# A change to a kernel

A Trainium2 kernel in raw Bass. Each change is traced through the code before it is run; then its result is given, and at the end why.

## The inputs

From the reference program:

~~~python
kernel_name = 'mk_flamingo_gated_d2_seqx_r8_6de8d7'
~~~

The reference program's inputs, by name, type and shape:

~~~text
x: float32 [16, 128, 256]
ctx_2048: float32 [16, 128, 256]
mask_Bx1x2048_fk1: float32 [16, 1, 256]
g_xattn: float32 [2]
g_ffn: float32 [2]
L0_xattn_time_decay: float32 [256]
L0_xattn_time_first: float32 [256]
L0_ffn_gate_w: float32 [704, 256]
L0_ffn_up_w: float32 [704, 256]
L0_ffn_down_w: float32 [256, 704]
L0_ffn_gate_s: float32 [704]
L0_ffn_up_s: float32 [704]
L0_ffn_down_s: float32 [256]
L1_xattn_Wq: float32 [128, 128]
L1_xattn_bq: float32 [128]
L1_xattn_Wk: float32 [128, 128]
L1_xattn_bk: float32 [128]
L1_xattn_Wv: float32 [128, 128]
L1_xattn_bv: float32 [128]
L1_ffn_Wg: float32 [256, 8]
L1_ffn_W1: float32 [8, 256, 352]
L1_ffn_W3: float32 [8, 256, 352]
L1_ffn_W2: float32 [8, 352, 256]
L1_ffn_sw1: float32 [256, 352]
L1_ffn_sw3: float32 [256, 352]
L1_ffn_sw2: float32 [352, 256]
~~~

## The kernel

This version passes the check below. Parts that the changes do not touch are left out, as marked.

~~~python
from contextlib import ExitStack
import concourse.bass as bass
from concourse import mybir
fp32 = mybir.dt.float32
bf16 = mybir.dt.bfloat16
u32 = mybir.dt.uint32
ALU = mybir.AluOpType
ACT = mybir.ActivationFunctionType
AX = mybir.AxisListType
P = 128
B, C = 16, 256
NG, GB = 4, 4
# ... lines 13 to 15 left out
HEADS, HD = 16, 8
T = 256
# ... lines 18 to 22 left out
EPS = 1e-5
MASK_Q, MASK_K, ONES = 48, 48, 54
STACK = 60
Q_PART = (0, 0, 0, 1, 1, 2)
K_PART = (0, 1, 2, 0, 1, 0)
def width(i, n):
    return min(P, n - i * P)
class Chain:
    def __init__(self, eng, sem, start=0):
        self.eng, self.sem, self.start, self.n = eng, sem, start, 0
    def do(self, ins):
        ins.then_inc(self.sem, 1)
        self.n += 1
        return self.n
    def wait(self, n=None):
        self.eng.wait_ge(self.sem, self.start + (self.n if n is None else n))
# ... lines 39 to 45 stand in the diff
    dispatched = nc.dram_tensor("dispatched", [SLOTS + B * P, C], fp32).ap()
    expert_out = nc.dram_tensor("expert_out", [SLOTS, C], fp32).ap()
    xt = x.rearrange("b p c -> p b c")
    ct = ctx.rearrange("b p c -> p b c")
    ot = out.rearrange("b p c -> p b c")
    with ExitStack() as keep:
        def sb(name, shape, dt=fp32, where=keep):
            return where.enter_context(nc.sbuf_tensor(name, shape, dt))
        def sem(name, where=keep):
            return where.enter_context(nc.semaphore(name))
        psum = keep.enter_context(nc.psum_tensor("psum", [P, 8 * 512], fp32))
        bank = [psum[:, i * 512:(i + 1) * 512] for i in range(8)]
        X = sb("X", [P, B, C])
# ... lines 59 to 61 left out
        stats = sb("stats", [P, GB, 6])
        mv = sb("mv", [P, GB, 2])
        veps = sb("veps", [P, GB])
        rstd = sb("rstd", [P, GB])
# ... lines 66 to 75 left out
        zeros = sb("zeros", [P, 2 * C])
        s_late = sem("s_late")
        s_alone = {e: sem(f"s_alone_{e}") for e in ("sp", "dve", "pe")}
        def alone(eng):
            eng.sem_inc(s_alone[{nc.sync: "sp", nc.vector: "dve", nc.tensor: "pe"}[eng]], 1)
        def layer_norm_steps(ch, src, dst, n, s_var, s_rstd, nth):
            for i in range(n):
                last = ch.do(ch.eng.bn_stats(stats[:, i, :], src(i)))
            ch.wait(last)
            alone(ch.eng)
            for i in range(n):
                last = ch.eng.bn_aggr(mv[:, i, :], stats[:, i, :])
                if i < n - 1:
                    ch.do(last)
            ch.do(last)
            ch.wait()
            ch.eng.tensor_scalar(veps[:, 0:n], mv[:, 0:n, 1], EPS, None, ALU.add).then_inc(s_var, 1)
            ch.eng.wait_ge(s_rstd, nth)
            for i in range(n):
                last = ch.eng.tensor_scalar(dst(i), src(i), mv[:, i, 0:1], rstd[:, i:i + 1],
                                            ALU.subtract, ALU.mult)
                if i < n - 1:
                    ch.do(last)
            return last
        LN_STEPS = lambda n: n + n + n - 1
        def power_step(eng, n, s_var, s_rstd, nth):
            eng.wait_ge(s_var, nth)
            eng.tensor_tensor(rstd[:, 0:n], veps[:, 0:n], neghalf[:, 0:n], ALU.pow).then_inc(s_rstd, 1)
        with ExitStack() as part:
            def sbp(name, shape, dt=fp32):
                return sb(name, shape, dt, part)
            def semp(name):
                return sem(name, part)
            at_one = []
            def primed(name):
                at_one.append(semp(name))
                return at_one[-1]
# ... lines 113 to 324 left out
            with nc.Block() as block:
                @block.sync
                def _(sp):
# ... lines 328 to 349 left out
                def _(act):
# ... lines 351 to 382 left out
                def _(pool):
# ... lines 384 to 406 left out
                def _(pe):
# ... lines 408 to 431 left out
                def _(dve):
# ... lines 433 to 457 left out
                    for r in range(3):
                        mch.wait()
                        mch.do(dve.tensor_copy(mparts[:, :, r, :], mtmp[:, :, :]))
                        if r < 2:
                            mch.wait()
                            mch.do(dve.tensor_tensor(mtmp[:, :, :], mtmp[:, :, :], mparts[:, :, r, :], ALU.subtract))
                    mch.wait()
# ... lines 465 to 470 left out
                    mch.wait()
# ... lines 472 to 474 left out
                    dve.tensor_tensor(dw[:, 0:NI - 1, :], dw[:, 0:NI - 1, :],
                                      dsb[:, :].unsqueeze(1).broadcast_to([P, NI - 1, C]), ALU.mult).then_inc(s_dv0, 1)
                    dve.tensor_tensor(dw[0:m, NI - 1, :], dw[0:m, NI - 1, :], dsb[0:m, :], ALU.mult).then_inc(s_dv0, 1)
# ... lines 478 to 482 left out
                    before = 4 + ch.n
                    with dve.Fori(0, NG - 1) as g:
# ... lines 485 to 497 left out
                        assert ch.n == CH1
                    ch = Chain(dve, s_dvech, before + CH1 * (NG - 1))
# ... lines 500 to 504 left out
            with nc.Block() as block:
                @block.sync
                def _(sp):
# ... lines 508 to 510 left out
                    for a in range(SLOTS // P // 2):
                        sp.dma_start(dz[a], zeros[:, :]).then_inc(s_mst, 16)
                    sp.wait_ge(s_mst, 16 * (2 + SLOTS // P // 2))
                @block.scalar
                def _(act):
                    act.wait_ge(s_late, 16 * 7)
        def store_x():
            with nc.Block() as block:
                @block.sync
                def _(sp):
                    with ExitStack() as st:
                        s_o = sem("s_store", st)
                        sp.dma_start(ot, X[:, :, :]).then_inc(s_o, 16)
                        sp.wait_ge(s_o, 16)
        if stop_after == 1:
            store_x()
            return
        with ExitStack() as part:
            def sbp(name, shape, dt=fp32):
# ... lines 530 to 539 stand in the diff
            VP = sbp("VP", [P, NS, 2, HEADS, 32])
            CX = sbp("CX", [P, NS, T])
# ... lines 542 to 548 stand in the diff
            NP = sbp("NP", [2 * HEADS, 3, P], bf16)
            PT = sbp("PT", [P, 2, 2, 4, T])
            AV = sbp("AV", [P, 2, T])
            RD = sbp("RD", [P, 2, 4, 4])
            YA = sbp("YA", [P, 2, P])
            a_init = semp("a_init")
            a_ones = semp("a_ones")
            a_cx = [semp(f"a_cx{k}") for k in range(NS)]
            a_qa = [semp(f"a_qa{k}") for k in range(NS)]
            a_mx = [semp(f"a_mx{k}") for k in range(NS)]
            a_dve = semp("a_dve")
            a_pool = semp("a_pool")
            a_var = semp("a_var")
            a_rstd = semp("a_rstd")
# ... lines 563 to 569 stand in the diff
            a_vf = semp("a_vf")
            a_vp = semp("a_vp")
            a_s = semp("a_s")
            a_red = semp("a_red")
# ... lines 574 to 704 stand in the diff
                        .rearrange("p j (i r) -> p j i r", r=9)[:, :, :, 0:8]
                    ch.do(dve.tensor_tensor(dst[:, :, 0:3, :], src,
                                            RD[:, tt, :, 0:3].unsqueeze(3).broadcast_to([P, 4, 3, 8]), ALU.mult))
                dst = YA[:, :, :].rearrange("p t (j i d) -> p t j i d", j=4, i=4)[:, :, :, 3, :]
# ... lines 709 to 754 stand in the diff
                        dst = VP[:, k, st, :, :].rearrange("p (j i) c -> p j i c", i=4)[:, :, i, lo:lo + 8]
                        src = VF[:, st, :].rearrange("p (j i d) -> p j i d", j=4, i=4)[:, :, i, :]
# ... lines 757 to 798 stand in the diff
                sp.wait_ge(a_mscr, 16 * (b + 1))
# ... lines 800 to 829 stand in the diff
                    for k in range(GB):
# ... lines 831 to 853 stand in the diff
                    pool.memset(QA[:, :, :, :].rearrange("p s h t -> p (s h t)").bitcast(fp32), 0.0).then_inc(a_init, 1)
                    pch.do(pool.memset(VP[:, :, :, :, :], 0.0))
                    pch.wait()
                    for i in range(4):
                        c = 9 * i + 8 if i < 3 else 8
                        pch.do(pool.memset(VP[:, :, :, :, :].rearrange("p s a (j i) c -> p (s a) j i c", i=4)[:, :, :, i, c], 1.0))
# ... lines 860 to 970 stand in the diff
        with ExitStack() as part:
            def sbp(name, shape, dt=fp32):
                return sb(name, shape, dt, part)
            def semp(name):
                return sem(name, part)
            at_one = []
            def primed(name):
                at_one.append(semp(name))
                return at_one[-1]
# ... lines 980 to 1057 left out
            with nc.Block() as block:
                @block.sync
                def _(sp):
# ... lines 1061 to 1097 left out
                def _(pool):
# ... lines 1099 to 1124 left out
                def _(act):
# ... lines 1126 to 1162 left out
                def _(pe):
# ... lines 1164 to 1243 left out
                def _(dve):
# ... lines 1245 to 1278 left out
                    ch.wait()
                    ch.do(dve.tensor_tensor(flat2(POS), flat2(INC), flat2(TOT), ALU.subtract))
                    ch.wait()
                    ch.do(dve.tensor_tensor(flat2(POS), flat2(POS), bank[4][:, 0:NE * B], ALU.add))
                    ch.wait()
                    ch.do(dve.tensor_tensor(key[:], OH[:], POS[:].rearrange("p e b -> p b e"), ALU.mult))
                    ch.wait()
                    ch.do(dve.tensor_reduce(pos[:], key[:], axis=AX.X, op=ALU.add))
                    ch.wait()
                    ch.do(dve.tensor_scalar(keepm[:], pos[:], float(CAP), None, ALU.is_lt))
                    ch.do(dve.tensor_scalar(flat[:], kmax[:], -float(CAP), float(SLOTS), ALU.mult, ALU.add))
                    ch.wait()
                    ch.do(dve.tensor_tensor(flat[:], flat[:], pos[:], ALU.add))
                    ch.wait()
                    ch.do(dve.tensor_tensor(flat[:], flat[:], tokf[:], ALU.subtract))
                    ch.wait()
                    ch.do(dve.tensor_tensor(flat[:], flat[:], keepm[:], ALU.mult))
                    ch.wait()
                    ch.do(dve.tensor_tensor(flat[:], flat[:], tokf[:], ALU.add))
                    ch.wait()
                    dve.tensor_copy(flat_u[:], flat[:]).then_inc(m_flat, 1)
                    ch.do(dve.tensor_scalar(fromf[:], flat[:], float(SLOTS - 1), None, ALU.min))
                    ch.wait()
                    dve.tensor_copy(from_u[:], fromf[:]).then_inc(m_flat, 1)
                    ch.do(dve.tensor_tensor(gate[:], gate[:], keepm[:], ALU.mult))
                    ch.wait()
                    dve.tensor_scalar(gate[:], gate[:], tg[:, 3:4], None, ALU.mult).then_inc(m_flat, 1)
                    before = LN_STEPS(GB) * NG + ch.n
                    with dve.Fori(0, NG) as g:
                        ch = Chain(dve, m_dve, before + NH * g)
                        for i in range(NH):
# ... lines 1310 to 1312 left out
                            ch.do(dve.scalar_tensor_tensor(out=H1[0:m, s, :], in0=TH[0:m, s, :], scalar=1.0,
                                                           in1=bank[2 * s][0:m, :], op0=ALU.add, op1=ALU.mult))
                            if i == 0:
                                dve.wait_ge(m_dn, 1 + 2 * g)
                            ch.wait()
                            dve.scalar_tensor_tensor(out=HS[0:m, i, :], in0=H1[0:m, s, :], scalar=0.5,
                                                     in1=bank[2 * s + 1][0:m, :], op0=ALU.mult, op1=ALU.mult).then_inc(m_h, 1)
                        for k in range(2):
                            dve.wait_ge(m_dn, 1 + 2 * g + k + 1)
                            xs = X[:, bass.ds(GB * g + 2 * k, 2), :].rearrange("p b c -> p (b c)")
                            dve.scalar_tensor_tensor(out=xs, in0=bank[6 + k], scalar=tg[:, 3:4], in1=xs,
                                                     op0=ALU.mult, op1=ALU.add).then_inc(m_xs, 1)
                    before += NH * NG
                    with dve.Fori(0, NE // 2) as e2:
                        ch = Chain(dve, m_dve, before + 2 * NH * e2)
                        for s in range(2):
                            e = 2 * e2 + s
                            for i in range(NH):
                                m = width(i, EH)
                                dve.wait_ge(e_th, NH * e + i + 1)
                                ch.do(dve.scalar_tensor_tensor(out=H1[0:m, i % 2, 0:CAP], in0=TH[0:m, i % 2, 0:CAP], scalar=1.0,
                                                               in1=bank[i][0:m, 0:CAP], op0=ALU.add, op1=ALU.mult))
                                if i == 0:
                                    dve.wait_ge(e_dn, 1 + e)
                                ch.wait()
                                dve.scalar_tensor_tensor(out=HE[0:m, i, :], in0=H1[0:m, i % 2, 0:CAP], scalar=0.5,
                                                         in1=bank[i][0:m, CAP:2 * CAP], op0=ALU.mult, op1=ALU.mult).then_inc(e_h, 1)
                    dve.wait_ge(m_xs, 1 + 2 * NG)
                    dve.wait_ge(m_flat, 3)
                    for t in range(B):
                        dve.wait_ge(m_gath[t // GB], 16 * GB)
                        dve.scalar_tensor_tensor(out=X[:, t, :], in0=GT_[:, t, :], scalar=gate[:, t:t + 1], in1=X[:, t, :],
                                                 op0=ALU.mult, op1=ALU.add).then_inc(m_out, 1)
def kernel(**inputs):
    import numpy as _np
    import concourse.bacc as _bacc
    from concourse import mybir as _mybir
# ... lines 1350 to 1363 stand in the diff
    }
    nc = _bacc.Bacc("TRN2", target_bir_lowering=False, num_devices=1)
    arrays, args = {}, []
    for name, v in laid.items():
        arrays[f"in_{name}"] = _np.ascontiguousarray(v)
        args.append(nc.dram_tensor(f"in_{name}", v.shape, _mybir.dt.from_np(v.dtype), kind="ExternalInput").ap())
    args.append(nc.dram_tensor("out_x", (B, P, C), fp32, kind="ExternalOutput").ap())
    flamingo_kernel(nc, *args)
    r = _run(nc, [arrays], core_ids=[0])
    return r.results[0]["out_x"]
~~~

## The check

Each version is built for the chip and then run in the instruction-level simulator with its race detector on. The run must end, and the outputs must be finite and agree with the reference within bounds. A version can fail by a data race, a semaphore race, a deadlock, NaN or inf, wrong values, a read of memory that it has not written, or a refusal by the build. The simulator fills memory that was never written with NaN and refuses most reads of bytes that still belong to an earlier tile.

## Change 1, to the kernel above

~~~diff
--- before.py
+++ after.py
@@ -39,7 +39,7 @@
 def flamingo_kernel(nc, x, ctx, mask, g_xattn, g_ffn, time_decay, time_first, gate_wT, up_wT, down_wT,
                     gate_s, up_s, down_s, wqT, bq, wkT, bk, wvT, bv, Wg, W1, W3, W2, sw1, sw3, sw2, out,
                     stop_after=9):
-    stack_scr = nc.dram_tensor("stack_scr", [2, 3, P, 2 * T], bf16).ap()
+    stack_scr = nc.dram_tensor("stack_scr", [2, 6, P, T], bf16).ap()
     max_scr = nc.dram_tensor("max_scr", [2, 3, 2 * HEADS, P], bf16).ap()
     qrow_scr = nc.dram_tensor("qrow_scr", [B, 12, T], bf16).ap()
     krow_scr = nc.dram_tensor("krow_scr", [B, 12, T], bf16).ap()
@@ -530,10 +530,6 @@
                 return sb(name, shape, dt, part)
             def semp(name):
                 return sem(name, part)
-            at_one = []
-            def primed(name):
-                at_one.append(semp(name))
-                return at_one[-1]
             NS = GB
             QA = sbp("QA", [P, NS, HEADS, T], bf16)
             KA = sbp("KA", [P, NS, HEADS, T], bf16)
@@ -542,7 +538,7 @@
             MB = sbp("MB", [P, NS, T])
             Z3 = sbp("Z3", [P, T])
             QK = sbp("QK", [P, 2 * T])
-            PARTS = sbp("PARTS", [P, 3, 2 * T], bf16)
+            PARTS = sbp("PARTS", [P, 6, T], bf16)
             VF = sbp("VF", [P, 2, P])
             MX = sbp("MX", [P, 2, HEADS, 2])
             NM = sbp("NM", [2 * HEADS, P])
@@ -563,7 +559,8 @@
             a_z3 = semp("a_z3")
             a_proj = semp("a_proj")
             a_qk = semp("a_qk")
-            a_split = semp("a_split")
+            a_part = semp("a_part")
+            a_rest = semp("a_rest")
             a_scr = semp("a_scr")
             a_mscr = semp("a_mscr")
             a_vps = semp("a_vps")
@@ -574,131 +571,138 @@
             a_mxT = semp("a_mxT")
             a_nm = semp("a_nm")
             a_np = semp("a_np")
-            a_st = primed("a_st")
+            a_st = semp("a_st")
             a_exp = semp("a_exp")
-            a_pv = primed("a_pv")
-            a_av = primed("a_av")
-            a_yT = primed("a_yT")
+            a_pv = semp("a_pv")
+            a_av = semp("a_av")
+            a_yT = semp("a_yT")
             a_ya = semp("a_ya")
-            a_yo = primed("a_yo")
-            a_x3 = primed("a_x3")
+            a_yo = semp("a_yo")
+            a_x3 = semp("a_x3")
             SBK = [bank[0], bank[1]]
             TBK = [psum[:, 2 * 512:4 * 512], psum[:, 4 * 512:6 * 512]]
             PVB, MISC = bank[6], bank[7]
-            AHEAD_S, AHEAD_Q = 2, 3
+            AHEAD_S, AHEAD_V, AHEAD_Q = 2, 3, 4
+            SLOTS8 = 8
+            TURN = 6
             def xb(b):
                 return X[:, bass.ds(b, 1), :].rearrange("p b c -> p (b c)")
             def at(g, k, ahead):
                 return g + (k + ahead) // GB, (k + ahead) % GB
-            def pe_proj(pe, g, k, misc_free):
-                b = GB * g + k
-                misc_free()
-                pe.wait_ge(a_z3, b + 1)
+            def later(count):
+                return not isinstance(count, int) or count > 0
+            def pe_proj(pe, g, k):
+                pe.wait_ge(a_z3, GB * g + k + 1)
                 pe.wait_ge(a_cx[k], 32 * (g + 1))
                 pe.matmul(MISC[:, 0:T], wq[:], Z3[:], start=True, stop=True)
                 pe.matmul(MISC[:, T:2 * T], wk[:], CX[:, k, :], start=True, stop=True).then_inc(a_proj, 1)
-            def pe_v(pe, g, k):
-                b = GB * g + k
-                pe.wait_ge(a_qk, 2 * b + 2)
+            def pe_v(pe, k):
                 for st in range(2):
                     last = pe.matmul(MISC[:, st * P:(st + 1) * P], CX[:, k, st * P:(st + 1) * P], wv[:],
                                      start=True, stop=True)
                 last.then_inc(a_vps, 1)
-            def pe_scores(pe, g, k, heads, first=False):
+            def pe_scores(pe, g, k, p):
                 b = GB * g + k
-                for h in heads:
-                    if h == 0:
-                        pe.wait_ge(a_qa[k], 16 * N_FILL * (g + 1))
-                    if not (first and h < 2):
+                if p == 0:
+                    pe.wait_ge(a_qa[k], 16 * N_FILL * (g + 1))
+                for h in (2 * p, 2 * p + 1):
+                    if later(HEADS * b + h - 1):
                         pe.wait_ge(a_red, HEADS * b + h - 1)
                     for tt in range(2):
                         last = pe.matmul(SBK[h % 2][:, tt * T:(tt + 1) * T], QA[:, k, h, tt * P:(tt + 1) * P],
                                          KA[:, k, h, :], start=True, stop=True)
                     last.then_inc(a_s, 1)
-            def pe_mxT(pe, g, k, misc_free):
-                misc_free()
+            def pe_mxT(pe, g, k):
                 pe.wait_ge(a_red, HEADS * (GB * g + k + 1))
                 pe.transpose(MISC[0:2 * HEADS, 0:P], MX[:, k % 2, :, :].rearrange("p h t -> p (h t)"),
                              ident[:]).then_inc(a_mxT, 1)
-            def pe_scoresT(pe, g, k, i, first=False):
+            def pe_scoresT(pe, g, k, i, st):
+                n = 8 * (GB * g + k) + 2 * i + st
+                if i == 0 and st == 0:
+                    pe.wait_ge(a_mx[k], 16 * (g + 1))
+                if later(n - 1):
+                    pe.wait_ge(a_exp, n - 1)
+                for j in range(4):
+                    h = 4 * j + i
+                    last = pe.matmul(TBK[st][:, j * T:(j + 1) * T],
+                                     KA[:, k, h, st * P:(st + 1) * P], QA[:, k, h, :], start=True, stop=True)
+                last.then_inc(a_st, 1)
+            def pe_pv(pe, g, k, i, st):
                 b = GB * g + k
-                if i == 0:
-                    pe.wait_ge(a_mx[k], 16 * (g + 1))
-                for st in range(2):
-                    n = 8 * b + 2 * i + st
-                    if not (first and 2 * i + st < 2):
-                        pe.wait_ge(a_exp, n - 1)
-                    for j in range(4):
-                        h = 4 * j + i
-                        last = pe.matmul(TBK[st][:, j * T:(j + 1) * T],
-                                         KA[:, k, h, st * P:(st + 1) * P], QA[:, k, h, :], start=True, stop=True)
-                    last.then_inc(a_st, 1)
-            def pe_pv(pe, g, k, i):
-                b = GB * g + k
-                if i == 0:
+                if i == 0 and st == 0:
                     pe.wait_ge(a_vp, b + 1)
-                    pe.wait_ge(a_av, 1 + b)
+                    if later(b):
+                        pe.wait_ge(a_av, b)
                 grp = 0 if i < 3 else 1
-                for st in range(2):
-                    pe.wait_ge(a_exp, 8 * b + 2 * i + st + 1)
-                    for j in range(4):
-                        last = pe.matmul(PVB[32 * j:32 * j + 32, grp * T:(grp + 1) * T],
-                                         VP[:, k, st, 4 * j + i, :], PT[:, i % 2, st, j, :],
-                                         start=(i in (0, 3) and st == 0), stop=(i in (2, 3) and st == 1))
+                pe.wait_ge(a_exp, 8 * b + 2 * i + st + 1)
+                for j in range(4):
+                    last = pe.matmul(PVB[32 * j:32 * j + 32, grp * T:(grp + 1) * T],
+                                     VP[:, k, st, 4 * j + i, :], PT[:, i % 2, st, j, :],
+                                     start=(i in (0, 3) and st == 0), stop=(i in (2, 3) and st == 1))
                 last.then_inc(a_pv, 1)
-            def pe_yT(pe, b, misc_free):
-                misc_free()
-                pe.wait_ge(a_av, 1 + b + 1)
+            def pe_yT(pe, b):
+                pe.wait_ge(a_av, b + 1)
                 for tt in range(2):
                     for grp in range(2):
                         last = pe.transpose(MISC[:, (2 * tt + grp) * P:(2 * tt + grp + 1) * P],
                                             AV[:, grp, tt * P:(tt + 1) * P], ident[:])
                 last.then_inc(a_yT, 1)
-            def pe_yo(pe, b, misc_free):
-                misc_free()
+            def pe_yo(pe, b):
                 pe.wait_ge(a_ya, b + 1)
                 for tt in range(2):
                     last = pe.transpose(MISC[:, tt * P:(tt + 1) * P], YA[:, tt, :], ident[:])
                 last.then_inc(a_yo, 1)
-            def dve_ln3(dve, ch, b):
-                dve.wait_ge(a_proj, b)
-                layer_norm_steps(ch, lambda i: xb(b), lambda i: Z3[:], 1, a_var, a_rstd, b + 1).then_inc(a_z3, 1)
+            def dve_stats(dve, ch, b):
+                ch.do(dve.bn_stats(stats[:, 0, :], xb(b)))
+                ch.wait()
+                alone(dve)
+                ch.do(dve.bn_aggr(mv[:, 0, :], stats[:, 0, :]))
+                ch.wait()
+                dve.tensor_scalar(veps[:, 0:1], mv[:, 0:1, 1], EPS, None, ALU.add).then_inc(a_var, 1)
+            def dve_z3(dve, b):
+                dve.wait_ge(a_rstd, b + 1)
+                if later(b):
+                    dve.wait_ge(a_proj, b)
+                dve.tensor_scalar(Z3[:], xb(b), mv[:, 0, 0:1], rstd[:, 0:1], ALU.subtract, ALU.mult).then_inc(a_z3, 1)
             def dve_qk(dve, g, k):
                 b = GB * g + k
                 dve.wait_ge(a_proj, b + 1)
-                dve.wait_ge(a_split, b)
+                dve.wait_ge(a_cx[k], 32 * (g + 1))
+                if later(b):
+                    dve.wait_ge(a_rest, 2 * b)
                 for c in range(2):
                     dve.scalar_tensor_tensor(out=QK[:, c * T:(c + 1) * T], in0=MISC[:, c * T:(c + 1) * T],
                                              scalar=bqk[:, c:c + 1], in1=MB[:, k, :], op0=ALU.add,
                                              op1=ALU.mult).then_inc(a_qk, 1)
             def dve_vf(dve, b):
                 dve.wait_ge(a_vps, b + 1)
-                dve.wait_ge(a_vp, b)
+                if later(b):
+                    dve.wait_ge(a_vp, b)
                 dve.tensor_tensor(VF[:, :, :], MISC[:, 0:T].rearrange("p (s c) -> p s c", s=2),
                                   bvb[:, :].unsqueeze(1).broadcast_to([P, 2, P]), ALU.add).then_inc(a_vf, 1)
-            def dve_reduce(dve, g, k, heads, first=False):
+            def dve_reduce(dve, g, k, h):
                 b, par = GB * g + k, k % 2
-                if heads[0] == 0 and not first:
+                if h == 0 and later(b - 1):
                     dve.wait_ge(a_mxT, b - 1)
-                for h in heads:
-                    dve.wait_ge(a_s, HEADS * b + h + 1)
-                    dve.tensor_reduce(MX[:, par, h, :], SBK[h % 2][:, :].rearrange("p (a s) -> p a s", a=2),
-                                      axis=AX.X, op=ALU.max).then_inc(a_red, 1)
-            def dve_y(dve, ch, b):
-                dve.wait_ge(a_yT, 1 + b + 1)
-                yt = MISC[:, :].rearrange("p (t g c) -> p t g c", t=2, g=2)
+                dve.wait_ge(a_s, HEADS * b + h + 1)
+                dve.tensor_reduce(MX[:, par, h, :], SBK[h % 2][:, :].rearrange("p (a s) -> p a s", a=2),
+                                  axis=AX.X, op=ALU.max).then_inc(a_red, 1)
+            yt = MISC[:, :].rearrange("p (t g c) -> p t g c", t=2, g=2)
+            def dve_sums(dve, ch, b):
+                dve.wait_ge(a_yT, b + 1)
                 den_a = yt[:, :, 0, :].rearrange("p t (j r) -> p t j r", j=4)[:, :, :, 0:27]\
                     .rearrange("p t j (i r) -> p t j i r", r=9)[:, :, :, :, 8]
                 den_b = yt[:, :, 1, :].rearrange("p t (j r) -> p t j r", j=4)[:, :, :, 8]
                 ch.do(dve.reciprocal(RD[:, :, :, 3], den_b))
                 for tt in range(2):
                     ch.do(dve.reciprocal(RD[:, tt, :, 0:3], den_a[:, tt]))
+            def dve_factors(dve, ch, b):
                 ch.wait()
                 for tt in range(2):
                     rd = RD[:, tt, :, :].rearrange("p j i -> p (j i)")
                     ch.do(dve.tensor_scalar(rd, rd, maskT[:, tt, bass.ds(b, 1)], tg[:, 1:2], ALU.mult, ALU.mult))
+            def dve_y(dve, ch, b):
                 ch.wait()
-                dve.wait_ge(a_yo, 1 + b)
                 for tt in range(2):
                     dst = YA[:, tt, :].rearrange("p (j i d) -> p j i d", j=4, i=4)
                     src = yt[:, tt, 0, :].rearrange("p (j r) -> p j r", j=4)[:, :, 0:27]\
@@ -709,46 +713,43 @@
                 src = yt[:, :, 1, :].rearrange("p t (j r) -> p t j r", j=4)[:, :, :, 0:8]
                 dve.tensor_tensor(dst, src, RD[:, :, :, 3].unsqueeze(3).broadcast_to([P, 2, 4, 8]), ALU.mult)\
                     .then_inc(a_ya, 1)
-            Y_STEPS = 7
             def dve_x3(dve, b):
-                dve.wait_ge(a_yo, 1 + b + 1)
+                dve.wait_ge(a_yo, b + 1)
                 dve.tensor_tensor(xb(b), xb(b), MISC[:, 0:T], ALU.add).then_inc(a_x3, 1)
+            def part_of(r):
+                return PARTS[:, r:6 - r:5 - 2 * r, :]
+            QK2 = QK[:, :].rearrange("p (c t) -> p c t", c=2)
+            def act_part(act, b, r):
+                if r == 0:
+                    act.wait_ge(a_qk, 2 * b + 2)
+                    if later(b):
+                        act.wait_ge(a_scr, 16 * b)
+                else:
+                    act.wait_ge(a_rest, 2 * b + 1)
+                act.activation(part_of(r), QK2, ACT.Copy).then_inc(a_part, 1)
             def act_nm(act, b):
                 act.wait_ge(a_mxT, b + 1)
-                act.wait_ge(a_np, b)
+                if later(b):
+                    act.wait_ge(a_np, b)
                 act.activation(NM[:], MISC[0:2 * HEADS, 0:P], ACT.Copy, scale=-1.0).then_inc(a_nm, 1)
-            def act_exp(act, g, k, i, first=False):
-                b = GB * g + k
-                for st in range(2):
-                    act.wait_ge(a_st, 1 + 8 * b + 2 * i + st + 1)
-                    if st == 0 and not first:
-                        act.wait_ge(a_pv, 1 + 4 * b + i - 1)
-                    act.activation(PT[:, i % 2, st, :, :].rearrange("p j t -> p (j t)"), TBK[st], ACT.Exp)\
-                        .then_inc(a_exp, 1)
+            def act_exp(act, g, k, i, st):
+                n = 8 * (GB * g + k) + 2 * i + st
+                act.wait_ge(a_st, n + 1)
+                if later(n - 3):
+                    act.wait_ge(a_pv, n - 3)
+                act.activation(PT[:, i % 2, st, :, :].rearrange("p j t -> p (j t)"), TBK[st], ACT.Exp)\
+                    .then_inc(a_exp, 1)
             def act_av(act, b):
-                act.wait_ge(a_pv, 1 + 4 * b + 4)
-                act.wait_ge(a_yT, 1 + b)
+                act.wait_ge(a_pv, 8 * b + 8)
                 act.activation(AV[:, :, :].rearrange("p a t -> p (a t)"), PVB[:, :], ACT.Copy).then_inc(a_av, 1)
-            def split(pool, pch, src, nil, parts):
-                for r in range(2):
-                    if r > 0:
-                        pch.wait()
-                    pch.do(pool.tensor_tensor(parts(r), src, nil, ALU.add))
-                    pch.wait()
-                    last = pool.tensor_tensor(src if r == 0 else parts(2), src, parts(r), ALU.subtract)
-                    if r == 0:
-                        pch.do(last)
-                return last
-            SPLIT_STEPS = 3
-            def pool_split(pool, pch, b):
-                pool.wait_ge(a_qk, 2 * b + 2)
-                pool.wait_ge(a_scr, 16 * b)
-                split(pool, pch, QK[:], zeros[:], lambda r: PARTS[:, r, :]).then_inc(a_split, 1)
-            def pool_vp(pool, g, k, first=False):
+            def pool_rest(pool, b, r):
+                pool.wait_ge(a_part, 2 * b + r + 1)
+                pool.tensor_tensor(QK2 if r == 0 else part_of(2), QK2, part_of(r), ALU.subtract).then_inc(a_rest, 1)
+            def pool_vp(pool, g, k):
                 b = GB * g + k
                 pool.wait_ge(a_vf, b + 1)
-                if not first:
-                    pool.wait_ge(a_pv, 1 + 4 * (b - 3))
+                if later(b - 3):
+                    pool.wait_ge(a_pv, 8 * (b - 3))
                 for st in range(2):
                     for i in range(4):
                         lo = 9 * i if i < 3 else 0
@@ -757,42 +758,53 @@
                         last = pool.tensor_tensor(dst, src, maskT[:, st, bass.ds(b, 1)].unsqueeze(2)
                                                   .broadcast_to([P, 4, 8]), ALU.mult)
                 last.then_inc(a_vp, 1)
-            def pool_np(pool, pch, g, k):
-                pool.wait_ge(a_nm, GB * g + k + 1)
-                pool.wait_ge(a_mscr, 16 * (GB * g + k))
-                split(pool, pch, NM[:], zeros[0:2 * HEADS, 0:P], lambda r: NP[:, r, :]).then_inc(a_np, 1)
-            N_FILL = 14
+            def pool_np(pool, pch, b):
+                pool.wait_ge(a_nm, b + 1)
+                if later(b):
+                    pool.wait_ge(a_mscr, 16 * b)
+                nil = zeros[0:2 * HEADS, 0:P]
+                for r in range(2):
+                    if r > 0:
+                        pch.wait()
+                    pch.do(pool.tensor_tensor(NP[:, r, :], NM[:], nil, ALU.add))
+                    pch.wait()
+                    last = pool.tensor_tensor(NM[:] if r == 0 else NP[:, 2, :], NM[:], NP[:, r, :], ALU.subtract)
+                    if r == 0:
+                        pch.do(last)
+                last.then_inc(a_np, 1)
+            NP_STEPS = 3
+            N_FILL = 8
             def sp_ctx(sp, g, k):
                 sp.dma_start(CX[:, k, :], ctx[bass.ds(GB * g + k, 1), :, :].rearrange("b p c -> (b p) c")).then_inc(a_cx[k], 16)
                 sp.dma_start(MB[:, k, :], mask[bass.ds(GB * g + k, 1), :].broadcast_to([P, T])).then_inc(a_cx[k], 16)
-            def sp_fill(sp, g, k, first=False):
+            def sp_fill(sp, g, k):
                 b = GB * g + k
-                if not first:
-                    sp.wait_ge(a_st, 1 + 8 * (b - 3))
+                if later(b - 3):
+                    sp.wait_ge(a_st, 8 * (b - 3))
                     alone(sp)
-                sp.wait_ge(a_split, b + 1)
+                sp.wait_ge(a_rest, 2 * b + 2)
                 alone(sp)
-                if not first:
-                    gg, kk = at(g, k, -2)
+                gg, kk = at(g, k, -2)
+                if later(b - 1):
                     sp.wait_ge(a_qa[kk], 16 * N_FILL * (gg + 1))
                 scr = stack_scr[k % 2]
                 sp.dma_start(scr.rearrange("r c t -> c r t"), PARTS[:, :, :]).then_inc(a_scr, 16)
                 sp.wait_ge(a_scr, 16 * (b + 1))
                 alone(sp)
-                for dst, part, lo in ((QA, Q_PART, 0), (KA, K_PART, T)):
-                    for r in range(6):
-                        sp.dma_start(dst[HD * r:HD * (r + 1), k, :, :],
-                                     scr[part[r], :, lo:lo + T].rearrange("(h d) t -> d h t", d=HD))\
-                          .then_inc(a_qa[k], 16)
+                for dst, parts, row in ((QA, (0, 3), 0), (KA, (3, 6), 0), (QA, (0, 2), 24), (KA, (4, 6), 24),
+                                        (QA, (0, 1), 40), (KA, (5, 6), 40)):
+                    lo, hi = parts
+                    sp.dma_start(dst[row:row + HD * (hi - lo), k, :, :],
+                                 scr[lo:hi, :, :].rearrange("r (d h) t -> (r d) h t", d=HD)).then_inc(a_qa[k], 16)
                 rows = lambda scr_, n: scr_[bass.ds(b, 1), 0:n, :].rearrange("b r t -> (b r) t").unsqueeze(1)\
                     .broadcast_to([n, HEADS, T])
                 sp.dma_start(QA[48:60, k, :, :], rows(qrow_scr, 12)).then_inc(a_qa[k], 16)
                 sp.dma_start(KA[48:54, k, :, :], rows(krow_scr, 6)).then_inc(a_qa[k], 16)
-            def sp_max(sp, g, k, first=False):
+            def sp_max(sp, g, k):
                 b = GB * g + k
                 sp.wait_ge(a_np, b + 1)
                 alone(sp)
-                if not first:
+                if later(b - 1):
                     gg, kk = at(g, k, -2)
                     sp.wait_ge(a_mx[kk], 16 * (gg + 1))
                 sp.dma_start(max_scr[k % 2].rearrange("r p c -> p r c"), NP[:, :, :]).then_inc(a_mscr, 16)
@@ -800,30 +812,44 @@
                 alone(sp)
                 sp.dma_start(QA[57:60, k, :, :], max_scr[k % 2].rearrange("r (h t) c -> r h (t c)", t=2))\
                   .then_inc(a_mx[k], 16)
+            def there(b, ahead=0):
+                return not isinstance(b, int) or 0 <= b + ahead < B
+            def turns(eng, slot, start, group):
+                for p in range(TURN):
+                    slot(start, 0, 0, p)
+                def turn(ch, g, k):
+                    for p in range(TURN, 8):
+                        slot(ch, g, k, p)
+                    for p in range(TURN):
+                        slot(ch, *at(g, k, 1), p)
+                with eng.Fori(0, NG - 1) as g:
+                    ch = group(g)
+                    for k in range(GB):
+                        turn(ch, g, k)
+                ch = group(NG - 1)
+                for k in range(GB):
+                    turn(ch, NG - 1, k)
             with nc.Block() as block:
                 @block.sync
                 def _(sp):
-                    for primed_sem in at_one:
-                        sp.sem_inc(primed_sem, 1)
                     for k in range(GB):
                         sp_ctx(sp, 0, k)
                     sp.wait_ge(a_init, 3)
                     for k in range(NS):
                         sp.dma_start(KA[54:60, k, :, :], krow_scr[0, 6:12, :].unsqueeze(1).broadcast_to([6, HEADS, T]))\
                           .then_inc(a_ones, 16)
-                    for b in range(AHEAD_Q):
-                        sp_fill(sp, 0, b, first=True)
-                    for b in range(AHEAD_S):
-                        sp_max(sp, 0, b, first=True)
+                    for b in range(AHEAD_V):
+                        sp_fill(sp, 0, b)
+                    sp_max(sp, 0, 0)
                     def sp_batch(g, k, last):
                         if not last:
                             sp.wait_ge(a_vps, GB * g + k + 1)
                             alone(sp)
                             sp_ctx(sp, g + 1, k)
-                        if not last or k + AHEAD_Q < GB:
-                            sp_fill(sp, *at(g, k, AHEAD_Q))
-                        if not last or k + AHEAD_S < GB:
-                            sp_max(sp, *at(g, k, AHEAD_S))
+                        if not last or k + 1 < GB:
+                            sp_max(sp, *at(g, k, 1))
+                        if not last or k + AHEAD_V < GB:
+                            sp_fill(sp, *at(g, k, AHEAD_V))
                     with sp.Fori(0, NG - 1) as g:
                         for k in range(GB):
                             sp_batch(g, k, False)
@@ -831,23 +857,23 @@
                         sp_batch(NG - 1, k, True)
                 @block.scalar
                 def _(act):
-                    for b in range(AHEAD_S):
-                        act_nm(act, b)
-                    act_exp(act, 0, 0, 0, first=True)
-                    def act_batch(g, k, last):
+                    for b in range(AHEAD_V):
+                        act_part(act, b, 0)
+                        act_part(act, b, 1)
+                    act_nm(act, 0)
+                    def slot(_, g, k, p):
                         b = GB * g + k
-                        for i in range(1, 4):
-                            act_exp(act, g, k, i)
-                        act_av(act, b)
-                        if not last or k + 1 < GB:
-                            act_exp(act, *at(g, k, 1), 0)
-                        if not last or k + AHEAD_S < GB:
-                            act_nm(act, b + AHEAD_S)
-                    with act.Fori(0, NG - 1) as g:
-                        for k in range(GB):
-                            act_batch(g, k, False)
-                    for k in range(GB):
-                        act_batch(NG - 1, k, True)
+                        if there(b):
+                            act_exp(act, g, k, p // 2, p % 2)
+                        if p == 0 and there(b, AHEAD_V):
+                            act_part(act, b + AHEAD_V, 0)
+                        if p == 0 and there(b, 1):
+                            act_nm(act, b + 1)
+                        if p == 1 and there(b, -1):
+                            act_av(act, b - 1)
+                        if p == 2 and there(b, AHEAD_V):
+                            act_part(act, b + AHEAD_V, 1)
+                    turns(act, slot, None, lambda g: None)
                 @block.gpsimd
                 def _(pool):
                     pch = Chain(pool, a_pool)
@@ -860,111 +886,114 @@
                     pch.wait()
                     for b in range(AHEAD_Q):
                         power_step(pool, 1, a_var, a_rstd, b + 1)
-                        pool_split(pool, pch, b)
-                        pool_vp(pool, 0, b, first=True)
-                    for b in range(AHEAD_S):
-                        pool_np(pool, pch, 0, b)
+                        if b < AHEAD_V:
+                            pool_rest(pool, b, 0)
+                            pool_rest(pool, b, 1)
+                            pool_vp(pool, 0, b)
+                    pool_np(pool, pch, 0)
                     before = pch.n
-                    def pool_batch(g, k, last):
-                        if not last or k + AHEAD_Q < GB:
-                            power_step(pool, 1, a_var, a_rstd, GB * g + k + AHEAD_Q + 1)
-                            pool_split(pool, pch, GB * g + k + AHEAD_Q)
-                            pool_vp(pool, *at(g, k, AHEAD_Q))
-                        if not last or k + AHEAD_S < GB:
-                            pool_np(pool, pch, *at(g, k, AHEAD_S))
-                    with pool.Fori(0, NG - 1) as g:
-                        pch = Chain(pool, a_pool, before + 2 * SPLIT_STEPS * GB * g)
-                        for k in range(GB):
-                            pool_batch(g, k, False)
-                        assert pch.n == 2 * SPLIT_STEPS * GB
-                    pch = Chain(pool, a_pool, before + 2 * SPLIT_STEPS * GB * (NG - 1))
-                    for k in range(GB):
-                        pool_batch(NG - 1, k, True)
+                    def slot(pch, g, k, p):
+                        b = GB * g + k
+                        if p == 0 and there(b, AHEAD_V):
+                            pool_rest(pool, b + AHEAD_V, 0)
+                        if p == 1 and there(b, 1):
+                            pool_np(pool, pch, b + 1)
+                        if p == 2 and there(b, AHEAD_V):
+                            pool_rest(pool, b + AHEAD_V, 1)
+                        if p == 5 and there(b, AHEAD_V):
+                            pool_vp(pool, *at(g, k, AHEAD_V))
+                        if p == 6 and there(b, AHEAD_Q):
+                            power_step(pool, 1, a_var, a_rstd, b + AHEAD_Q + 1)
+                    turns(pool, slot, pch, lambda g: Chain(pool, a_pool, before + NP_STEPS * (1 + GB * g)))
                 @block.tensor
                 def _(pe):
-                    for b in range(AHEAD_Q):
-                        pe_proj(pe, 0, b, lambda: pe.wait_ge(a_vf, b))
-                        pe_v(pe, 0, b)
+                    for b in range(AHEAD_V):
+                        if b > 0:
+                            pe.wait_ge(a_vf, b)
+                        pe_proj(pe, 0, b)
+                        pe.wait_ge(a_qk, 2 * b + 2)
+                        pe_v(pe, b)
                     pe.wait_ge(a_init, 3)
                     pe.wait_ge(a_ones, 16 * NS)
-                    for b in range(AHEAD_S):
-                        pe_scores(pe, 0, b, range(HEADS), first=(b == 0))
-                        pe_mxT(pe, 0, b, lambda: pe.wait_ge(*((a_vf, AHEAD_Q) if b == 0 else (a_nm, b))))
-                    pe_scoresT(pe, 0, 0, 0, first=True)
-                    def pe_batch(g, k, last):
+                    for p in range(8):
+                        pe_scores(pe, 0, 0, p)
+                    pe.wait_ge(a_vf, AHEAD_V)
+                    pe_mxT(pe, 0, 0)
+                    for p in range(8):
+                        pe_scores(pe, 0, 1, p)
+                    pe.wait_ge(a_nm, 1)
+                    pe_proj(pe, 0, AHEAD_V)
+                    def slot(_, g, k, p):
                         b = GB * g + k
-                        more_q = not last or k + AHEAD_Q < GB
-                        more_s = not last or k + AHEAD_S < GB
-                        if more_q:
-                            def free():
-                                pe.wait_ge(a_nm, b + AHEAD_S)
-                                pe.wait_ge(a_x3, 1 + b)
-                            pe_proj(pe, *at(g, k, AHEAD_Q), free)
-                        for i in range(1, 5):
-                            if more_s:
-                                pe_scores(pe, *at(g, k, AHEAD_S), range(4 * i - 4, 4 * i))
-                            if i < 4:
-                                pe_scoresT(pe, g, k, i)
-                            elif not last or k + 1 < GB:
-                                pe_pv(pe, g, k, 3)
-                                pe_scoresT(pe, *at(g, k, 1), 0)
+                        i, st = p // 2, p % 2
+                        if there(b, AHEAD_S):
+                            pe_scores(pe, *at(g, k, AHEAD_S), p)
+                        if there(b):
+                            pe_scoresT(pe, g, k, i, st)
+                        if i > 0 and there(b):
+                            pe_pv(pe, g, k, i - 1, st)
+                        elif i == 0 and there(b, -1):
+                            pe_pv(pe, *at(g, k, -1), 3, st)
+                        if p == 0 and there(b, 1):
+                            if there(b, AHEAD_V):
+                                pe.wait_ge(a_qk, 2 * (b + AHEAD_V) + 2)
+                            pe_mxT(pe, *at(g, k, 1))
+                        if p == 2 and there(b, -1):
+                            if there(b, 1):
+                                pe.wait_ge(a_nm, b + 2)
+                            pe_yT(pe, b - 1)
+                        if p == 4 and there(b, -1):
+                            pe_yo(pe, b - 1)
+                        if p == 5 and there(b, AHEAD_V):
+                            if there(b, -1):
+                                pe.wait_ge(a_x3, b)
                             else:
-                                pe_pv(pe, g, k, 3)
-                            if i < 4:
-                                pe_pv(pe, g, k, i - 1)
-                            if i == 2 and more_q:
-                                pe_v(pe, *at(g, k, AHEAD_Q))
-                        if more_q:
-                            pe_yT(pe, b, lambda: pe.wait_ge(a_vf, b + AHEAD_Q + 1))
-                        else:
-                            pe_yT(pe, b, lambda: pe.wait_ge(a_x3, 1 + b))
-                        if more_s:
-                            pe_mxT(pe, *at(g, k, AHEAD_S), lambda: pe.wait_ge(a_ya, b + 1))
-                            pe_yo(pe, b, lambda: pe.wait_ge(a_nm, b + AHEAD_S + 1))
-                        else:
-                            pe_yo(pe, b, lambda: None)
-                    with pe.Fori(0, NG - 1) as g:
-                        for k in range(GB):
-                            pe_batch(g, k, False)
-                    for k in range(GB):
-                        pe_batch(NG - 1, k, True)
+                                pe.wait_ge(a_nm, 2)
+                            pe_v(pe, at(g, k, AHEAD_V)[1])
+                        if p == 7 and there(b, AHEAD_Q):
+                            pe.wait_ge(a_vf, b + AHEAD_V + 1)
+                            pe_proj(pe, *at(g, k, AHEAD_Q))
+                    turns(pe, slot, None, lambda g: None)
                 @block.vector
                 def _(dve):
                     dve.memset(KA[:, :, :, :].rearrange("p s h t -> p (s h t)").bitcast(fp32), 0.0).then_inc(a_init, 2)
                     ch = Chain(dve, a_dve)
-                    for b in range(AHEAD_Q):
-                        dve_ln3(dve, ch, b)
-                        dve.wait_ge(a_cx[b], 32)
+                    for b in range(AHEAD_V):
+                        dve_stats(dve, ch, b)
+                        dve_z3(dve, b)
                         dve_qk(dve, 0, b)
                         dve_vf(dve, b)
-                    for b in range(AHEAD_S):
-                        dve_reduce(dve, 0, b, range(HEADS), first=True)
+                    for h in range(HEADS):
+                        dve_reduce(dve, 0, 0, h)
+                    dve_stats(dve, ch, AHEAD_V)
+                    for h in range(HEADS):
+                        dve_reduce(dve, 0, 1, h)
+                    dve_z3(dve, AHEAD_V)
                     before = ch.n
-                    per_group = GB * (LN_STEPS(1) + Y_STEPS)
-                    def dve_batch(ch, g, k, last):
+                    per_batch = 2 + 3 + 2 + 2
+                    def slot(ch, g, k, p):
                         b = GB * g + k
-                        more_q = not last or k + AHEAD_Q < GB
-                        more_s = not last or k + AHEAD_S < GB
-                        if more_q:
-                            gq, kq = at(g, k, AHEAD_Q)
-                            dve_ln3(dve, ch, b + AHEAD_Q)
-                            dve.wait_ge(a_cx[kq], 32 * (gq + 1))
-                            dve_qk(dve, gq, kq)
-                        for i in range(4):
-                            if more_s:
-                                dve_reduce(dve, *at(g, k, AHEAD_S), range(4 * i, 4 * i + 4))
-                            if i == 1 and more_q:
-                                dve_vf(dve, b + AHEAD_Q)
-                        dve_y(dve, ch, b)
-                        dve_x3(dve, b)
-                    with dve.Fori(0, NG - 1) as g:
-                        ch = Chain(dve, a_dve, before + per_group * g)
-                        for k in range(GB):
-                            dve_batch(ch, g, k, False)
-                        assert ch.n == per_group, ch.n
-                    ch = Chain(dve, a_dve, before + per_group * (NG - 1))
-                    for k in range(GB):
-                        dve_batch(ch, NG - 1, k, True)
+                        if p == 0 and there(b, AHEAD_V):
+                            dve_qk(dve, *at(g, k, AHEAD_V))
+                        if p == 6 and there(b, AHEAD_Q):
+                            dve_stats(dve, ch, b + AHEAD_Q)
+                        if there(b, AHEAD_S):
+                            dve_reduce(dve, *at(g, k, AHEAD_S), 2 * p)
+                        if p == 3 and there(b, -1):
+                            dve_factors(dve, ch, b - 1)
+                        if there(b, AHEAD_S):
+                            dve_reduce(dve, *at(g, k, AHEAD_S), 2 * p + 1)
+                        if p == 2 and there(b, -1):
+                            dve_sums(dve, ch, b - 1)
+                        if p == 3 and there(b, -1):
+                            dve_y(dve, ch, b - 1)
+                        if p == 4 and there(b, -1):
+                            dve_x3(dve, b - 1)
+                        if p == 5 and there(b, AHEAD_V):
+                            dve_vf(dve, b + AHEAD_V)
+                        if p == 6 and there(b, AHEAD_Q):
+                            dve_z3(dve, b + AHEAD_Q)
+                    turns(dve, slot, ch, lambda g: Chain(dve, a_dve, before + per_batch * GB * g))
         if stop_after == 2:
             store_x()
             return
@@ -1350,14 +1379,15 @@
     from concourse.bass_utils import run_bass_kernel_spmd as _run
     a = {k: _np.asarray(v) for k, v in inputs.items()}
     column = lambda v: v.reshape(-1, P).T
+    by_dim = _np.arange(P).reshape(HEADS, HD).T.reshape(-1)
     laid = {
         "x": a["x"], "ctx": a["ctx_2048"], "mask": a["mask_Bx1x2048_fk1"].reshape(B, T),
         "g_xattn": a["g_xattn"], "g_ffn": a["g_ffn"],
         "time_decay": column(a["L0_xattn_time_decay"]), "time_first": column(a["L0_xattn_time_first"]),
         "gate_wT": a["L0_ffn_gate_w"].T, "up_wT": a["L0_ffn_up_w"].T, "down_wT": a["L0_ffn_down_w"].T,
         "gate_s": a["L0_ffn_gate_s"], "up_s": a["L0_ffn_up_s"], "down_s": a["L0_ffn_down_s"],
-        "wqT": a["L1_xattn_Wq"].T, "bq": column(a["L1_xattn_bq"]),
-        "wkT": a["L1_xattn_Wk"].T, "bk": column(a["L1_xattn_bk"]),
+        "wqT": a["L1_xattn_Wq"][by_dim].T, "bq": column(a["L1_xattn_bq"][by_dim]),
+        "wkT": a["L1_xattn_Wk"][by_dim].T, "bk": column(a["L1_xattn_bk"][by_dim]),
         "wvT": a["L1_xattn_Wv"].T, "bv": a["L1_xattn_bv"],
         "Wg": a["L1_ffn_Wg"], "W1": a["L1_ffn_W1"], "W3": a["L1_ffn_W3"], "W2": a["L1_ffn_W2"],
         "sw1": a["L1_ffn_sw1"], "sw3": a["L1_ffn_sw3"], "sw2": a["L1_ffn_sw2"],
~~~

### Trace

1. Inventory in diff order.
 - `stack_scr` becomes [2,6,P,T], `PARTS` becomes [P,6,T], and `primed` and `at_one` go from this part.
 - `a_split` is replaced by `a_part` and `a_rest`. `a_st`, `a_pv`, `a_av`, `a_yT`, `a_yo` and `a_x3` start at 0. The aheads become 2, 3, 4, with `TURN = 6`.
 - PE helpers lose their `misc_free` arguments, and `a_pv` now counts 8 per batch.
 - DVE: the layer norm is cut into `dve_stats` and `dve_z3`, and `dve_y` into sums, factors and y.
 - ACT takes the bf16 rounding (`act_part`) and Pool the subtraction (`pool_rest`).
 - SP fills with 6+2 DMAs (`N_FILL = 8`).
 - `turns` drives slots p = 0..7 per batch. Weights and biases are permuted by `by_dim`.

2. Do the new parts line up? `part_of(r)` is `PARTS[:, r:6 - r:5 - 2 * r, :]`: r=0 gives rows 0,5; r=1 gives 1,4; r=2 gives 2,3. The order is q0 q1 q2 k2 k1 k0. The fills pair (0,3) with (3,6): q0k2, q1k1, q2k0. Then (0,2) with (4,6): q0k1, q1k0. Then (0,1) with (5,6): q0k0. These are the six products of `Q_PART` and `K_PART`. `by_dim` puts row d*16+h first to last, and `"r (d h) t -> (r d) h t"` with d=8 matches it. The strides merge, since 8*16*T = P*T.

3. Split ordering. `act_part` r=0 waits `a_qk` 2b+2 and `a_scr` 16b. `pool_rest` waits `a_part` 2b+r+1. `act_part` r=1 waits `a_rest` 2b+1. `dve_qk` waits `a_rest` 2b before overwriting `QK`. Closed. ScalarE writing bf16 to SBUF and Pool working on SBUF only are legal.

4. Fill reuse. `sp.wait_ge(a_st, 8 * (b - 3))` covers every scoresT of batch b-4, which shares slot k. The scratch wait is 16*8*(gg+1) on batch b-2; eight DMAs of 16 match. In the loop at g=0,k=0 the `a_st` wait is 0, and `sp_max` for b=1 waits `a_mx[3]` at 16*(g-1+1)=0. Both mean no predecessor, which is right for those batches.

5. Chain counts. DVE per batch: stats 2, sums 3, factors 2, y 2, which is 9 = `per_batch`. The slots before the loop (b=0, p<6) use no DVE chain step. Pool's initial slots run `pool_np(1)`, 3 steps, hence `1 + GB * g`. These agree.

6. Removed waits on buffers. `act_av` no longer waits `a_yT`. Its `a_pv` 8b+8 comes from pv(b,3,1) on PE at turn b+1 p=1, after yT(b-1) at turn b p=2; the Trainium skill's tensor engine page says matmuls complete in program order, so `AV` is free. `dve_y` no longer waits `a_yo`, but `dve_x3(b-1)` on the same queue did. `act_exp` waits `a_pv` n-3, so the PT slot used by n-4 is free. `pe_scoresT` with `a_exp` n-1 frees its `TBK[st]`.

7. Deadlock? A middle turn b=5: DVE p=0 needs proj(8), issued by PE at turn 4 p=7. PE p=4 yo(4) needs `a_ya` 5 from DVE p=3, which needs only scores already issued at p=3. PE p=5 v(8) needs `a_x3` 5 from DVE p=4, whose scores precede yo. PE p=7 proj(9) needs z3(9) at DVE p=6 and `rstd` from Pool p=6. Pool p=5 needs vf(8), which follows v(8). No cycle appears.

8. Bank 7 (`MISC`) in a middle turn b. proj(b+3) from turn b-1 is released by `a_qk`, mxT(b+1) by `a_nm` b+2, yT(b-1) by `a_ya` b, yo(b-1) by `a_x3` b, and v(b+3) by `a_vf` b+4. Turn 0: p=5 waits `a_nm` 2 in place of x3. Every reader is closed there.

9. The tail of `MISC`, where the conditions fall away.
 - b=12: v(15) is the last V product; `if p == 7 and there(b, AHEAD_Q)` is false, so no `a_vf` wait follows.
 - b=13, p=0: mxT(14) has no `a_qk` or `a_vf` wait. Does it overwrite v(15) under `dve_vf(15)`? It waits `a_red` 16*15=240. The last reduce of batch 14 is on DVE at turn 12 p=7, after `dve_vf(15)` at p=5 on the strict FIFO queue. Closed.
 - b=14, p=0: mxT(15) waits `a_red` 256, whose last reduce is at turn 13 p=7, after x3(12) at p=4. Closed. p=2: yT(13) waits `a_nm` 16, closed. p=4: yo(13) writes `MISC[:, 0:256]`; `dve_x3(13)` reads it.
 - b=15, p=2: `if there(b, 1)` is `there(15, 1)`, false. `pe_yT(pe, 14)` then waits only `a_av` 15 before writing all of bank 7. Is x3(13) finished?

10. Search for another path from x3(13) to yT(14). `a_x3` is waited only at `if p == 5 and there(b, AHEAD_V)`, false from b=13 on. PE's waits between yo(13) and yT(14) are `a_exp`, `a_mx[3]` 64, `a_vp` 16 and `a_av` 15.
 - `a_exp` and `a_av` come from ACT, which in these turns waits only `a_st`, `a_pv` and `a_mxT`, all PE. ACT has no `a_qk` wait after batch 15's parts.
 - `a_mx[3]` goes back through SP, `pool_np(15)` and `act_nm(15)` to mxT(15) at turn 14 p=0, before yo(13).
 - `a_vp` 16 goes back to `dve_vf(15)` at DVE turn 12 p=5.
 - Scores stop at b=13 (`there(14, 2)` is false), so no `a_red` wait remains.
 - `a_ya` 15 is waited first at turn 15 p=4, after yT(14).

 No DVE signal issued after x3(13) reaches PE before yT(14). The removed code held it: `pe_yT(pe, b, lambda: pe.wait_ge(a_x3, 1 + b))`.

11. The same gap recurs at b=16, p=2: yT(15) against x3(14), with only `a_av` 16. Both are a TensorE write and a VectorE read of bank 7, same partitions and columns; the PSUM page of the Trainium skill makes a same-bank, same-quadrant access by two engines a collision. PE does much other work between yo(13) and yT(14), so values would probably survive, but nothing enforces it.

12. Weighing. The middle turns, counts, layouts and reuse waits hold. The last two `pe_yT` calls into `MISC` have no ordering after the preceding residual add, and this lack is present on every schedule. A detector that follows semaphore ordering should report it as a data race on PSUM bank 7; the remaining chance is a detector that judges only by actual overlap in time. The forecast is a data race.

Verdict before the run: it fails with a data race (chance of passing: 13 in 100).

### Result

The version failed with a data race.

~~~text
PsumBankConflict: PSUM bank conflict (core 0): PE WRITE(psum) and the earlier DVE READ(psum) both use PSUM bank 7, partitions 0-31, and nothing orders them: the earlier instruction is DVE instruction #739 and engine PE is only synchronized with DVE instructions through #738.
Prior Instruction I-4342 : DVE TensorTensor wait:S[a_yo]>=14 out=[dt.float32@X_set+3328:[[4096, 128], [1, 256]]] in=[dt.float32@X_set+3328:[[4096, 128], [1, 256]], dt.float32@psum_set+3584:[[4096, 128], [1, 256]]] op=AluOpType.add  update:S[a_x3]++1
Current Instruction I-3481 :  PE Matmult wait:S[a_av]>=15 out=[dt.float32@psum_set+3584:[[4096, 128], [1, 128]]] in=[dt.float32@ident_set:[[128, 128], [1, 128]], dt.float32@AV_set:[[512, 128], [1, 128]]] start_tensor_calc=True stop_tensor_calc=True is_transpose=True tile_size=(128, 128) tile_position=(0, 0) 
~~~

## Trying a fix

Steps 9 to 11 found this. The message's PE write at a_av>=15 is yT(14). Its earlier DVE read, I-4342 with a_yo>=14, is x3(13). PE waits on neither a_nm nor a_x3 there. An else branch waiting for a_x3 b-1 also covers yT(15).

~~~diff
--- before.py
+++ after.py
@@ -942,4 +942,6 @@
                             if there(b, 1):
                                 pe.wait_ge(a_nm, b + 2)
+                            else:
+                                pe.wait_ge(a_x3, b - 1)
                             pe_yT(pe, b - 1)
                         if p == 4 and there(b, -1):
~~~

The new waits are 14 at b=15 and 15 at b=16, exactly the counts that x3(13) and x3(14) leave. Each add needs only yo from the turn before, already issued by PE, so no deadlock arises. No count or buffer changes, and middle turns are untouched. The remaining risk is a fault hidden in the last turn or an earlier layout error that only the value comparison shows; this weighs little. A pass is expected. Chance of passing: 90 in 100.

The patched version passed the check.

The pass confirms the forecast: the message's pair is ordered and no hidden fault stopped the run. It does not show that the wait at b=16 was needed, as no run tested it apart from the one at b=15; the patched version was not run on a chip. This cures the fault with real ordering. It gives up the freedom of these two `pe_yT` calls to run ahead of the preceding residual add.

## Why change 1 failed

The deciding rule, in the message and on the Trainium skill's PSUM page, is that two engines must not touch one bank and quadrant unordered. Before the change, the branch of `pe_batch` without `more_q` supplied the order: it waited `a_x3` at `1 + b`, on a semaphore primed by one.

The page measures error 1004 and wrong data for overlapping accesses. A chip is therefore exposed if DVE lags; whether it would lag here was not run.

The trace in hindsight. Steps 9 and 10 decided it, before the run.

Step 10 has one false statement: ACT "waits only `a_st`, `a_pv` and `a_mxT`, all PE". In slot b=14, p=0, `act_nm(act, 15)` also waits `a_np` 15, which Pool raises in `pool_np(14)`. That wait leads back to `act_nm(14)` and `mxT(14)`, before `yo(13)`, so the conclusion stands.

Step 11's second gap follows from the code but was not reported, since the failing run stopped at the first. The patched version closes both. The result also settles step 12's doubt: the checker judges by ordering.

To carry over. When a shared PSUM bank passes through a ring of users and the releasing wait sits under a bound such as `there(b, 1)`, replay the last trips and, for each write still issued, name the wait that covers the previous reader.
